# A change to a kernel

A Trainium2 kernel in raw Bass. Each change is traced through the code before it is run; then its result is given, and at the end why.

## The inputs

From the reference program:

~~~python
kernel_name = 'mk_seq_preln_d1_jaxref_r4_92ee07'
_drawn_inputs = setup_inputs
def setup_inputs(seed: int=0):
    np.random.seed(seed)
    _w = jnp.asarray
    def _L0_attn_setup():
        import jax, jax.numpy as jnp
        import numpy as np
        B, L, IN_DIM = (4, 512, 256)
        H, D = (16, 64)
        OUT_DIM = 256
        key = jax.random.key(seed)
        k1, k2, k3 = jax.random.split(key, 3)
        inputs = jax.random.normal(k1, (B, L, IN_DIM), dtype=jnp.float32)
        W_qkv = jax.random.normal(k2, (IN_DIM, 3 * H * D), dtype=jnp.float32) * IN_DIM ** (-0.5)
        W_out = jax.random.normal(k3, (H * D, OUT_DIM), dtype=jnp.float32) * (H * D) ** (-0.5)
        return {'inputs': inputs, 'W_qkv': W_qkv, 'W_out': W_out}
    _L0_attn_in = _L0_attn_setup()
    def _L0_ffn_setup():
        import jax, jax.numpy as jnp
        import numpy as np
        ALPHA = 1.0
        key = jax.random.key(seed)
        ks = jax.random.split(key, 7)
        B, S, IN, OUT = (8, 2048, 256, 256)
        RANK, DDIM, UDIM = (4, 100, 50)
        return {'hidden_states': jax.random.normal(ks[0], (B, S, IN), dtype=jnp.float32), 'W': jax.random.normal(ks[1], (OUT, IN), dtype=jnp.float32) * 0.02, 'b': jax.random.normal(ks[2], (OUT,), dtype=jnp.float32) * 0.02, 'lora_down': jax.random.normal(ks[3], (RANK, DDIM), dtype=jnp.float32) * 0.1, 'lora_up': jax.random.normal(ks[4], (UDIM, RANK), dtype=jnp.float32) * 0.1, 'down_aux': jax.random.normal(ks[5], (DDIM, IN), dtype=jnp.float32) * 0.03, 'up_aux': jax.random.normal(ks[6], (OUT, UDIM), dtype=jnp.float32) * 0.03}
    _L0_ffn_in = _L0_ffn_setup()
    _d = {'L0_attn_inputs': _L0_attn_in['inputs'], 'L0_attn_W_qkv': _L0_attn_in['W_qkv'], 'L0_attn_W_out': _L0_attn_in['W_out'], 'L0_ffn_W': _L0_ffn_in['W'], 'L0_ffn_b': _L0_ffn_in['b'], 'L0_ffn_lora_down': _L0_ffn_in['lora_down'], 'L0_ffn_lora_up': _L0_ffn_in['lora_up'], 'L0_ffn_down_aux': _L0_ffn_in['down_aux'], 'L0_ffn_up_aux': _L0_ffn_in['up_aux']}
    _x0 = _d['L0_attn_inputs']
    _d['L0_attn_inputs'] = jax.random.normal(jax.random.fold_in(jax.random.key(seed), 1), (2, 2048, 256), dtype=_x0.dtype)
    del _x0
    return _d
def setup_inputs(seed=0):
    import zlib
    import numpy as np
    out = dict(_drawn_inputs(seed))
    spreads = {}
    factors = {'L0_ffn_b': 2.939,
     'L0_ffn_lora_down': 3.004,
     'L0_ffn_lora_up': 3.341,
     'L0_ffn_down_aux': 3.105,
     'L0_ffn_up_aux': 3.089}
    for name, (base, spread) in spreads.items():
        noise = np.random.default_rng([zlib.crc32(name.encode()), seed]).standard_normal(out[name].shape)
        drawn = base * np.exp(spread * noise) if base else spread * noise
        out[name] = jnp.asarray(drawn.astype(out[name].dtype))
    for name, factor in factors.items():
        out[name] = (out[name] * factor).astype(out[name].dtype)
    return out
~~~

## The kernel

This version passes the check below. Parts that the changes do not touch are left out, as marked.

~~~python
from contextlib import ExitStack
import concourse.bass as bass
from concourse import mybir
P = 128
F32 = mybir.dt.float32
F32R = mybir.dt.float32r
BF16 = mybir.dt.bfloat16
ALU = mybir.AluOpType
ACT = mybir.ActivationFunctionType
AX = mybir.AxisListType
HEADS = 16
TILE = 512
NB = TILE // P
# ... lines 14 to 16 left out
LOADS = 2
# ... lines 18 to 33 left out
def wait_apart(eng, sem, value, other, least):
    value = value if isinstance(value, int) else eng.to_reg(value)
    eng.wait_ge(other, least)
    eng.wait_ge(sem, value)
# ... lines 38 to 70 left out
def project_qkv(nc, x, w_qkv, q_t, k_t, v, consts, lead, L):
# ... lines 72 to 75 left out
    QK = 2 * hd // P
    VH = hd // TILE
# ... lines 78 to 83 left out
    D = P // 2
# ... lines 85 to 87 left out
    head = lambda h: slice(h * D, (h + 1) * D)
# ... lines 89 to 92 left out
    chunk_at, diff_at, after = {}, {}, (0, 0)
# ... lines 94 to 99 left out
        after = (T, g)
# ... lines 101 to 104 left out
    with ctx:
# ... lines 106 to 142 left out
        def sink(T, g):
# ... lines 144 to 146 left out
            nb, half = divmod(g - QK, VH)
            return v[bass.ds(T * TILE + nb * P, P), half * TILE:(half + 1) * TILE]
        with nc.Block() as block:
            @block.sync
            def _(sp):
# ... lines 152 to 180 left out
                def place_first_max():
                    sp.wait_ge(lead["max_rows_ready"], 1)
                    sp.wait_ge(lead["shift_cleared"], 1)
                    for h in range(2):
                        for i, rows in enumerate((max_high, max_low)):
                            sp.dma_start(shift[h * D + i:h * D + i + 1, :].rearrange("o (b i) -> o b i", i=P),
# ... lines 187 to 209 left out
            def _(pe):
# ... lines 211 to 218 left out
                def group(T, u, g, first=False):
# ... lines 220 to 224 left out
                    for c in range(C):
                        for a, b in (("hi", "hi"), ("lo", "hi"), ("hi", "lo")):
# ... lines 227 to 230 left out
                            else:
                                nb, half = divmod(g - QK, VH)
                                lhs = xt[:, c, nb * P:(nb + 1) * P]
                                rhs = w[:, c, 2 * hd + half * TILE:2 * hd + (half + 1) * TILE]
# ... lines 235 to 237 left out
                def chunk_products(k):
# ... lines 239 to 248 left out
                    if diagonal:
                        for side in range(2):
                            cols = slice(width - P + side * D, width - P + (side + 1) * D)
# ... lines 252 to 394 left out
            def _(pool):
                make_constants(nc, pool, consts, constants)
                nc.gpsimd.memset(shift[:], 0.0).then_inc(lead["shift_cleared"], 1)
                for p in range(LOADS):
                    for which in range(2):
                        pool.wait_ge(lead["split_hi"], 2 * p + which + 1)
                        for half in range(PIECE_TILES):
                            part = slice(p * PIECE + half * TILE, p * PIECE + (half + 1) * TILE)
                            lo, hi = (q_lo, q_hi) if which else (k_lo, k_hi)
                            nc.gpsimd.tensor_tensor(lo[:, part], raw[:, p, which, half * TILE:(half + 1) * TILE],
# ... lines 405 to 431 left out
def attention(nc, q_t, k_t, v, o_t, r_t, w_out, batches, scale, consts, lead, tail):
    hd, tokens = q_t.shape
    L = tokens // batches
    D = hd // HEADS
    assert 2 * D == P and batches == 2
    PAIRS = HEADS // 2
    TI = L // TILE
    KB = L // P
    PIECE = L // LOADS
    units = [(t, j) for t in range(TI) for j in range(NB * (t + 1))]
# ... lines 442 to 448 left out
    plan = plan_chunks(chunks, NB, TI, PIECE // P)
# ... lines 450 to 452 left out
    DIAG = NB * TI
    LAST_ITEM = 2 * PAIRS - 1
    RING = 3
    starts = {NB * t * (t + 1) // 2: t for t in range(TI)}
    def late_tile(n, s, previous):
# ... lines 458 to 460 left out
        return [(n, t - 1)] if t else [(n - 1, TI - 1)]
    def ring_uses(following):
        uses = []
        for s in range(0, U, 2):
# ... lines 465 to 468 left out
            if s in starts:
                uses.append(("denom", (starts[s] - 1) % TI))
# ... lines 471 to 481 left out
        before = {}
# ... lines 483 to 510 left out
                    sum_pool_read[n, t] = dve_ops
                sum_ready[n, t] = dve_ops
            elif j:
                pool_adds += 1
                freed[n, s] = ("pool", pool_adds)
                if j == 1:
                    freed[n, s - 1] = ("pool", pool_adds)
                pool_done[n, t] = pool_adds
    AHEAD = 2
    PR = 8
    LOS = 2 * TI
    assert U % PR == 0 and U % 2 == 0 and LOS == len(LO_SLOTS)
    head = lambda h: slice(h * D, (h + 1) * D)
    late_keys = lambda h, side: consts["late_keys"][head(h), side + 1 - h, :]
    early_queries = lambda h, side: consts["early_queries"][head(h), side + 1 - h, :]
    ctx = ExitStack()
    with ctx:
        sb = lambda name, shape, dt=F32: ctx.enter_context(nc.sbuf_tensor("b_" + name, shape, dt))
        ps = lambda name, shape: ctx.enter_context(nc.psum_tensor("b_" + name, shape, F32))
        sem = lambda name: ctx.enter_context(nc.semaphore("b_" + name))
        tail["dve_ops"] = dve_ops
        split = [lead["split"], sb("split1", [P, 4, L], F32R)]
        k_hi, k_lo, q_hi, q_lo = ([split[u][:, i, :] for u in range(2)] for i in range(4))
        shift = [lead["shift"], sb("shift1", [P, L], BF16)]
        v_in = [lead["v_in"], sb("v_in1", [P, KB, P])]
        raw = [lead["raw"][:, i, :, :] for i in range(LOADS)]
        probs = [sb(f"probs{i}", [P, 2, TILE]) for i in range(PR)]
        sum_pool = sb("sum_pool", [P, 2, TILE])
        o_raw, o_norm, recip, sum_dve = tail["o_raw"], tail["o_norm"], tail["recip"], tail["sum_dve"]
        den_row, den_spread, recip_spread = tail["den_row"], tail["den_spread"], tail["recip_spread"]
        KC = hd // P
        parts = [slice(p * KC // PARTS, (p + 1) * KC // PARTS) for p in range(PARTS)]
        wo_halves = [slice(0, KC // 2), slice(KC // 2, KC)]
        WO_SLOTS = (4, 5)
        PART_SLOTS = [12 + 3 * p for p in range(PARTS)]
        part_max, neg_max = lead["part_max"], lead["neg_max"]
        max_high, max_low = lead["max_high"], lead["max_low"]
        scores = [ps(f"scores{i}", [P, 2, TILE]) for i in range(2)]
        ring = ps("ring", [P, RING, TILE])
        o_acc = ps("o_acc", [P, TILE])
        raw_loaded = lead["raw_loaded"]
        v_loaded = [lead["v_loaded"], sem("v_loaded1")]
        shift_cleared = lead["shift_cleared"]
        split_hi, split_lo = lead["split_hi"], lead["split_lo"]
        chunk_made, chunk_reduced = lead["chunk_made"], lead["chunk_reduced"]
        neg_max_ready, max_turned, max_rows_ready = lead["neg_max_ready"], lead["max_turned"], lead["max_rows_ready"]
        max_placed = [lead["max_placed"], sem("max_placed1")]
        scores_made = sem("scores_made")
        exp_done = sem("exp_done")
        pv_done = sem("pv_done")
        pool_added = sem("pool_added")
        o_copied, o_ready, o_stored = tail["o_copied"], tail["o_ready"], tail["o_stored"]
        dve_added, denom_made = tail["dve_added"], tail["denom_made"]
        den_copied, den_moved, inverted = tail["den_copied"], tail["den_moved"], tail["inverted"]
        inverse_stored, recip_loaded = tail["inverse_stored"], tail["recip_loaded"]
        wo_loaded = sem("wo_loaded")
        def split_diff(eng, vec, m, u, i):
            part, which = divmod(i, 2)
            p, half = divmod(part, TI // LOADS)
            cols = slice(part * TILE, (part + 1) * TILE)
            inner = slice(half * TILE, (half + 1) * TILE)
            lo, hi = (q_lo, q_hi) if which else (k_lo, k_hi)
            eng.wait_ge(split_hi, m * 2 * LOADS + 2 * p + which + 1)
            vec.tensor_tensor(lo[u][:, cols], raw[p][:, which, inner], halves(hi[u][:, cols]),
                              ALU.subtract).then_inc(split_lo, 1)
        with nc.Block() as block:
            @block.sync
            def _(sp):
                def load_piece(item, p):
                    pair, b = item
                    cols = slice(b * L + p * PIECE, b * L + (p + 1) * PIECE)
                    for i, src in enumerate((k_t, q_t)):
                        sp.dma_start(raw[p][:, i, :], src[bass.ds(pair * P, P), cols]).then_inc(raw_loaded[p], 16)
                def load_v(item):
                    pair, b = item
                    src = v[b * L:(b + 1) * L, bass.ds(pair * P, P)].rearrange("(j p) c -> p j c", p=P)
                    sp.dma_start(v_in[b][:], src).then_inc(v_loaded[b], 16)
                def store_o(n, item, t):
                    pair, b = item
                    wait_apart(sp, o_ready, n * TI + t + 1 + 2, o_stored, 1)
# ... lines 591 to 601 stand in the diff
                    for h in range(2):
                        sp.dma_start(recip[h * D:(h + 1) * D, :], r_t[t, h:h + 1, :].broadcast_to([D, TILE])
                                     ).then_inc(recip_loaded, 16)
                def load_first_o(first, past):
                    sp.wait_ge(split_lo, LOS * (LAST_ITEM + 1))
                    sp.wait_ge(o_stored, 16 * TI * LAST_ITEM + 1)
                    for p in range(first, past):
                        ks = parts[p]
                        sp.dma_start(tail["o_in"][0][:, ks, :], o_t[ks.start * P:ks.stop * P, 0:TILE].rearrange(
                            "(k p) t -> p k t", p=P)).then_inc(tail["first_loaded"][p], 16)
                def load_second_o():
                    sp.dma_start(tail["o_in"][1][:], o_t[:, TILE:2 * TILE].rearrange("(k p) t -> p k t", p=P)
                                 ).then_inc(tail["o_loaded"][1], 16)
                def place_max(m, u):
                    wait_apart(sp, max_rows_ready, m + 1, shift_cleared, 2)
                    for h in range(2):
                        for i, rows in enumerate((max_high, max_low)):
                            sp.dma_start(shift[u][h * D + i:h * D + i + 1, :].rearrange("o (b i) -> o b i", i=P),
                                         rows[h * KB:(h + 1) * KB, :]).then_inc(max_placed[u], 16)
                def item(pair, u, following, second, previous=True):
                    n = pair * 2 + u
                    nxt = (pair + u, 1 - u)
                    if following:
                        wait_apart(sp, pv_done, n * U + 1 + PR, o_stored, 1)
                        load_v(nxt)
                    if previous:
                        invert(n - 1, TI - 1)
                        store_o(n - 1, (pair - 1 + u, 1 - u), TI - 1)
                    if not following:
                        load_first_o(0, 2)
                    invert(n, 0)
                    store_o(n, (pair, u), 0)
                    for p in range(LOADS):
                        if second:
                            wait_apart(sp, split_lo, (n + 1) * LOS + (p + 1) * (LOS // LOADS), o_stored, 1)
                            load_piece((pair + 1, u), p)
                        if not following:
                            if p == 0:
                                load_first_o(2, PARTS)
                            else:
                                load_second_o()
                        invert(n, p + 1)
                        store_o(n, (pair, u), p + 1)
                    if following:
                        place_max(n + 1, 1 - u)
                sp.sem_inc(o_stored, 1)
                for of_engine in lead["stored"]:
                    for of_stage in of_engine:
                        sp.wait_ge(of_stage, lead["all_stored"])
                sp.dma_start(consts["wo_raw"][:], w_out.rearrange("(k p) n -> p k n", p=P)).then_inc(wo_loaded, 16)
                for n in range(2 * PAIRS):
                    item(n // 2, n % 2, n < LAST_ITEM, n + 1 < LAST_ITEM, n > 0)
            @block.tensor
            def _(pe):
                def score_unit(n, u, s):
                    t, j = units[s]
                    if s == 0:
                        pe.wait_ge(split_lo, n * LOS + LOS)
                        pe.wait_ge(max_placed[u], (n - u) * 32 + 64)
                    pe.wait_ge(exp_done, n * U + s + 1)
                    off = off_of(t, j)
                    lo = min(off, TILE - 2 * P)
                    queries = slice(t * TILE + lo, (t + 1) * TILE)
                    keys = slice(j * P, (j + 1) * P)
                    diagonal = j >= NB * t
                    for h in range(2):
                        nc.tensor.matmul(scores[s % 2][:, h, lo:TILE], consts["first_rows"][head(h), :],
                                         shift[u][head(h), queries], start=True, stop=False)
                    for term, (a, b) in enumerate(((k_hi, q_hi), (k_hi, q_lo), (k_lo, q_hi))):
                        for h in range(2):
                            last = nc.tensor.matmul(scores[s % 2][:, h, lo:TILE], a[u][head(h), keys],
                                                    b[u][head(h), queries], start=False,
                                                    stop=(term == 2 and not diagonal))
                    if diagonal:
                        for side in range(2):
                            cols = slice(off + side * D, off + (side + 1) * D)
                            for h in range(2):
                                last = nc.tensor.matmul(scores[s % 2][:, h, cols], late_keys(h, side),
                                                        consts["pick"][head(h), :], start=False, stop=(side == 1))
                    last.then_inc(scores_made, 1)
                def ring_free(n, before):
                    for (kind, which), i, back in before:
# ... lines 684 to 687 left out
                        else:
                            pe.wait_ge(den_copied, (n + back) * TI + which + 2 - (TI if which == TI - 1 else 0))
                def chunk_products(u, k, rowwise):
# ... lines 691 to 698 left out
                    if diagonal:
                        for side in range(2):
                            cols = slice(width - P + side * D, width - P + (side + 1) * D)
# ... lines 702 to 714 left out
                def pv_unit(n, u, s):
                    t, j = units[s]
                    off = off_of(t, j)
                    if s == 0:
                        pe.wait_ge(v_loaded[u], (n - u) * 8 + 16)
                    if j == 0:
                        pe.wait_ge(o_copied, n * TI + t + 1)
                    pe.wait_ge(exp_done, n * U + s + 1 + 2)
                    for h in range(2):
                        last = nc.tensor.matmul(o_acc[head(h), off:], v_in[u][:, j, head(h)],
                                                probs[s % PR][:, h, off:], start=(j == 0), stop=(j == NB * t + NB - 1))
                    last.then_inc(pv_done, 1)
                def denominators(n, t, now, before):
                    pe.wait_ge(dve_added, sum_ready[n, t])
                    ring_free(now, before)
                    denom = ring[:, ring_banks["denom", t][0], :]
                    for c in range(4):
                        h, half = divmod(c, 2)
                        cols = slice(half * DEN, (half + 1) * DEN)
                        last = nc.tensor.matmul(denom[c * P // 4:(c + 1) * P // 4, 0:DEN], consts["ones"][:, 0:P // 4],
                                                sum_dve[t % 2][:, h, cols], start=True, stop=True)
                    last.then_inc(denom_made, 1)
                def item(pair, u, following, previous=True):
                    n = pair * 2 + u
                    for s in range(0, U, 2):
                        places = plan[s // 2] if following else ((), (), ())
                        assert s + AHEAD < U or not any(places)
                        for e in range(2):
                            ahead = s + e + AHEAD
                            if ahead < U:
                                for k in places[e]:
                                    chunk(n + 1, 1 - u, k)
                                score_unit(n, u, ahead)
                            elif following:
                                score_unit(n + 1, 1 - u, ahead - U)
                        for k in places[2]:
                            chunk(n + 1, 1 - u, k)
                        if following and s // 2 == LAST_CHUNK_PAIR:
                            turn_max(n + 1)
                        for e in range(2):
                            pv_unit(n, u, s + e)
                        for late in late_tile(n, s, previous):
                            denominators(*late, n, ring_before[following]["denom", late[1]])
                pe.sem_inc(pv_done, PR)
                for s in range(AHEAD):
                    score_unit(0, 0, s)
                for n in range(2 * PAIRS):
                    item(n // 2, n % 2, n < LAST_ITEM, n > 0)
            @block.scalar
            def _(act):
                def split_copy(u, p, which, loads):
                    cols = slice(p * PIECE, (p + 1) * PIECE)
                    if which == 0:
                        act.wait_ge(raw_loaded[p], loads)
                        nc.scalar.copy(k_hi[u][:, cols], raw[p][:, 0, :]).then_inc(split_hi, 1)
                    else:
                        nc.scalar.copy(q_hi[u][:, cols], raw[p][:, 1, :]).then_inc(split_hi, 1)
                def exponentials(n, s):
                    t, j = units[s]
                    off = off_of(t, j)
                    act.wait_ge(scores_made, n * U + s + 1)
                    act.wait_ge(pv_done, n * U + s + 1)
                    if (n, s) >= (0, PR):
                        adder, count = freed[(n, s - PR) if s >= PR else (n - 1, s - PR + U)]
                        act.wait_ge(dve_added if adder == "dve" else pool_added, count)
                    nc.scalar.activation(probs[s % PR][:, :, off:], scores[s % 2][:, :, off:], ACT.Exp,
                                         scale=scale).then_inc(exp_done, 1)
                def copy_o(n, t):
                    slot = [s for s, (a, _) in enumerate(units) if a == t][-1]
                    act.wait_ge(pv_done, n * U + slot + 1 + PR)
                    act.wait_ge(o_ready, n * TI + t + 1)
                    nc.scalar.copy(o_raw[t % 2][:], o_acc[:]).then_inc(o_copied, 1)
                def weights_high(i):
                    ks = wo_halves[i]
                    act.wait_ge(wo_loaded, 16)
                    act.wait_ge(scores_made, LAST_ITEM * U)
                    nc.scalar.copy(tail["wo_hi"][:, ks, :], consts["wo_raw"][:, ks, :]).then_inc(tail["w_hi_ready"], 1)
                def first_high(p):
                    act.wait_ge(tail["first_loaded"][p], 16)
                    act.wait_ge(scores_made, LAST_ITEM * U)
                    nc.scalar.copy(tail["o_hi"][:, parts[p], :], tail["o_in"][0][:, parts[p], :]).then_inc(tail["o_hi_ready"], 1)
                def copy_denominators(n, t):
                    act.wait_ge(denom_made, n * TI + t + 1)
# ... lines 798 to 803 stand in the diff
                        if (n, s) == (0, 2):
                            for of_engine in lead["stored"]:
                                for of_stage in of_engine:
                                    act.wait_ge(of_stage, lead["all_stored"])
                        exponentials(n, s)
                        if s == 0 and following:
                            act.wait_ge(scores_made, n * U + 1)
                        for late in late_tile(n, s - 1, previous):
                            copy_o(*late)
                        for late in late_tile(n, s - 3, previous):
                            copy_denominators(*late)
                        if following:
                            for p in range(LOADS):
                                for which in range(2):
                                    if HI_SLOTS[p][which] == s:
                                        split_copy(1 - u, p, which, (n + 2) * 32)
                        else:
                            if s in WO_SLOTS:
                                weights_high(WO_SLOTS.index(s))
                            if s in PART_SLOTS:
                                first_high(PART_SLOTS.index(s))
                act.sem_inc(exp_done, 2)
                act.sem_inc(o_copied, 1)
                act.sem_inc(den_copied, 1)
                act.sem_inc(den_moved, 1)
                for n in range(2 * PAIRS):
                    item(n // 2, n % 2, n < LAST_ITEM, n > 0)
                copy_o(LAST_ITEM, TI - 1)
            @block.vector
            def _(dve):
                def reduce_chunk(m, k, rowwise, turn):
                    ib, c = chunks[k]
                    width = min(TILE, (ib + 1) * P - c * TILE)
                    dve.wait_ge(chunk_made, m * CH + turn + 1)
                    for h in range(2):
                        nc.vector.tensor_reduce(part_max[:, h, ib, c:c + 1], rowwise[h][:, 0:width], AX.X,
                                                ALU.max).then_inc(chunk_reduced, 1)
                def finish_max(m):
                    dve.wait_ge(chunk_reduced, (m + 1) * 2 * CH)
                    nc.vector.tensor_reduce(neg_max[:, 0:2 * KB].rearrange("p (h b) -> p h b", h=2), part_max[:],
                                            AX.X, ALU.max, negate=True).then_inc(neg_max_ready, 1)
                def take_rows(m):
                    dve.wait_ge(max_turned, m + 1)
                    turned = ring[:, ring_banks["turn", 0][0], 0:P]
                    nc.vector.tensor_copy(max_high[:], turned).then_inc(lead["max_high_ready"], 1)
                    dve.wait_ge(lead["max_high_ready"], m + 1)
                    nc.vector.tensor_tensor(max_low[:], turned, max_high[:], ALU.subtract).then_inc(max_rows_ready, 1)
                def add_unit(n, s):
                    t, j = units[s]
                    d = j - NB * t
                    off = max(d, 0) * P
                    if j == first_dve(n, t) and d < 0:
                        return
                    dve.wait_ge(exp_done, n * U + s + 1 + 2)
                    if j == first_dve(n, t) + 1 and first_dve(n, t) < NB * t:
                        nc.vector.tensor_tensor(sum_dve[t % 2][:], probs[(s - 1) % PR][:], probs[s % PR][:],
                                                ALU.add).then_inc(dve_added, 1)
                        return
                    if j == first_dve(n, t) and t == 0:
                        nc.vector.tensor_copy(sum_dve[t % 2][:], probs[s % PR][:]).then_inc(dve_added, 1)
                        return
                    if j == first_dve(n, t):
                        dve.wait_ge(pool_added, pool_done[n, t])
                        nc.vector.tensor_tensor(sum_dve[t % 2][:], sum_pool[:], probs[s % PR][:],
                                                ALU.add).then_inc(dve_added, 1)
                        return
                    dve.wait_ge(dve_added, dve_before[n, s])
                    nc.vector.tensor_tensor(sum_dve[t % 2][:, :, off:], sum_dve[t % 2][:, :, off:], probs[s % PR][:, :, off:],
                                            ALU.add).then_inc(dve_added, 1)
                    if d == NB - 1 and first_dve(n, t) < NB * t:
                        dve.wait_ge(dve_added, dve_before[n, s] + 1)
                        dve.wait_ge(pool_added, pool_done[n, t])
                        nc.vector.tensor_tensor(sum_dve[t % 2][:], sum_dve[t % 2][:], sum_pool[:], ALU.add
                                                ).then_inc(dve_added, 1)
                def weights_low(i):
                    ks = wo_halves[i]
                    dve.wait_ge(tail["w_hi_ready"], i + 1)
                    dve.wait_ge(pv_done, LAST_ITEM * U + PR)
                    nc.vector.tensor_tensor(tail["wo_lo"][:, ks, :], consts["wo_raw"][:, ks, :], halves(tail["wo_hi"][:, ks, :]),
                                            ALU.subtract).then_inc(tail["w_lo_ready"], 1)
                def first_low(p):
                    dve.wait_ge(tail["o_hi_ready"], p + 1)
                    nc.vector.tensor_tensor(tail["o_lo"][:, parts[p], :], tail["o_in"][0][:, parts[p], :],
# ... lines 887 to 892 stand in the diff
                    for s, (t, j) in enumerate(units):
                        places = plan[s // 2] if following else ((), (), ())
                        for here in places[1:] if s % 2 else places[:1]:
                            for k in here:
                                reduce_chunk(n + 1, k, [ring[:, bank, :] for bank in ring_banks["chunk", k]],
                                             turn_of[k])
                        if following and s == 2 * LAST_CHUNK_PAIR:
                            finish_max(n + 1)
                        if following and s == 2 * LAST_CHUNK_PAIR + 1:
                            take_rows(n + 1)
                        if dve_adds(n, s):
                            add_unit(n, s)
                        for late in late_tile(n, s - 5, previous):
                            reciprocals(*late)
                        if not following and s - 1 in WO_SLOTS:
                            weights_low(WO_SLOTS.index(s - 1))
                        if not following and s - 1 in PART_SLOTS:
                            first_low(PART_SLOTS.index(s - 1))
                for n in range(2 * PAIRS):
                    item(n // 2, n % 2, n < LAST_ITEM, n > 0)
            @block.gpsimd
            def _(pool):
                def normalise(n, t):
                    pool.wait_ge(recip_loaded, (n * TI + t + 1) * 32)
                    pool.wait_ge(o_copied, n * TI + t + 2)
                    pool.wait_ge(o_stored, (n * TI + t) * 16 + 1)
                    nc.gpsimd.tensor_tensor(o_norm[:], o_raw[t % 2][:], recip[:], ALU.mult).then_inc(o_ready, 1)
                def item(pair, u, following, previous=True):
                    n = pair * 2 + u
                    for s, (t, j) in enumerate(units):
                        if j and not dve_adds(n, s):
                            pool.wait_ge(exp_done, n * U + s + 1 + 2)
                            if j == 1:
                                pool.wait_ge(dve_added, sum_ready[n, t - 1])
                                first = probs[(s - 1) % PR][:]
                            else:
                                pool.wait_ge(pool_added, freed[n, s - 1][1])
                                first = sum_pool[:]
                            nc.gpsimd.tensor_tensor(sum_pool[:], first, probs[s % PR][:], ALU.add
                                                    ).then_inc(pool_added, 1)
                        if following and s in LO_SLOTS:
                            split_diff(pool, nc.gpsimd, n + 1, 1 - u, LO_SLOTS.index(s))
                        for late in late_tile(n, s - (10 if following else 6), previous):
                            normalise(*late)
                pool.sem_inc(o_ready, 2)
                nc.gpsimd.memset(shift[1][:], 0.0).then_inc(shift_cleared, 1)
                for n in range(2 * PAIRS):
                    item(n // 2, n % 2, n < LAST_ITEM, n > 0)
def project_and_ffn(nc, x, o_t, r_t, bias, ffn_weights, out, consts, tail):
    w_t, down_t, up_t, down_aux, up_aux_t = ffn_weights
    rank, udim = up_t.shape
    ddim = down_aux.shape[0]
    tokens, cin = x.shape
    hd = o_t.shape[0]
    KC = hd // P
    C = cin // P
    tiles = tokens // TILE
    ctx = ExitStack()
    with ctx:
        sb = lambda name, shape, dt=F32: ctx.enter_context(nc.sbuf_tensor("c_" + name, shape, dt))
        sem = lambda name: ctx.enter_context(nc.semaphore("c_" + name))
        w_in = sb("w_in", [P, C, cin])
        down = sb("down", [ddim, rank])
        aux = sb("aux", [ddim, cin])
        up = sb("up", [rank, udim])
        up_aux = sb("up_aux", [udim, cin])
        d_sb = sb("d_sb", [rank, cin])
        t_sb = sb("t_sb", [udim, cin])
        w_ffn_t = sb("w_ffn_t", [P, C, cin])
        wo_raw = consts["wo_raw"]
        wo_hi, wo_lo = tail["wo_hi"], tail["wo_lo"]
        bias_rows = sb("bias_rows", [P, cin])
        o_in = tail["o_in"]
        o_hi = [tail["o_hi"], sb("o_hi1", [P, KC, TILE], F32R)]
        o_lo = [tail["o_lo"], sb("o_lo1", [P, KC, TILE], F32R)]
        x_in = [sb(f"x_in{u}", [P, NB, cin]) for u in range(2)]
        x1 = [sb(f"x1{u}", [P, NB, cin]) for u in range(2)]
        x1b = [sb(f"x1b{u}", [P, NB, cin]) for u in range(2)]
        x_norm = [sb(f"x_norm{u}", [P, NB, cin]) for u in range(2)]
        out_sb = [sb(f"out_sb{u}", [P, NB, cin]) for u in range(2)]
# ... lines 973 to 1012 left out
        with nc.Block() as block:
            @block.sync
            def _(sp):
# ... lines 1016 to 1036 left out
                def finish_last_o():
                    sp.wait_ge(tail["den_copied"], o_tiles + 1)
                    for c in range(4):
                        h, half = divmod(c, 2)
                        sp.dma_start(tail["den_spread"][half * P // 2:(half + 1) * P // 2, h, :],
                                     tail["den_row"][c * P // 4:c * P // 4 + 1, :].rearrange("o (p i) -> o p i", i=NB)
                                     ).then_inc(tail["den_moved"], 16)
                    sp.wait_ge(tail["inverted"], o_tiles)
                    sp.dma_start(r_t[last_t].rearrange("h (p i) -> p h i", i=NB), tail["recip_spread"][:]
                                 ).then_inc(tail["inverse_stored"], 16)
                    sp.wait_ge(tail["inverse_stored"], o_tiles * 16)
# ... lines 1048 to 1051 left out
                    sp.dma_start(o_t[hd - P:hd, tokens - TILE:tokens], tail["o_norm"][:]).then_inc(tail["o_stored"], 16)
# ... lines 1053 to 1064 left out
                sp.wait_ge(tail["o_stored"], 16 * o_tiles + 1)
# ... lines 1066 to 1074 left out
            def _(pe):
# ... lines 1076 to 1115 left out
                for c in range(4):
                    h, half = divmod(c, 2)
                    cols = slice(half * DEN, (half + 1) * DEN)
# ... lines 1119 to 1129 left out
                pe.wait_ge(tail["den_copied"], o_tiles + 1)
# ... lines 1131 to 1135 left out
            def _(act):
# ... lines 1137 to 1149 left out
                act.wait_ge(tail["den_moved"], (o_tiles - 1) * 64 + 1)
                nc.scalar.copy(tail["den_row"][:], last_denom).then_inc(tail["den_copied"], 1)
# ... lines 1152 to 1163 left out
            def _(dve):
# ... lines 1165 to 1207 left out
                dve.wait_ge(tail["den_moved"], o_tiles * 64 + 1)
                nc.vector.reciprocal(tail["recip_spread"][:], tail["den_spread"][:]).then_inc(tail["inverted"], 1)
# ... lines 1210 to 1220 left out
            def _(pool):
# ... lines 1222 to 1224 left out
                pool.wait_ge(tail["o_stored"], (o_tiles - 1) * 16 + 1)
# ... lines 1226 to 1236 left out
def attend(nc, rows, w_qkv, w_out, bias, ffn_weights, out_rows, drams, batches, length, scale, consts):
    q_t, k_t, v, o_t, r_t = drams
    with ExitStack() as ctx:
# ... lines 1240 to 1259 left out
        with ExitStack() as later:
# ... lines 1261 to 1264 left out
            tail = {
# ... lines 1266 to 1269 left out
                "den_row": sb("den_row", [P, DEN]),
                "den_spread": sb("den_spread", [P, 2, NB]),
# ... lines 1272 to 1281 left out
            for name in ("den_copied", "den_moved", "inverted", "inverse_stored", "recip_loaded", "o_ready", "o_stored",
# ... lines 1283 to 1337 left out
~~~

## The check

Each version is built for the chip and then run in the instruction-level simulator with its race detector on. The run must end, and the outputs must be finite and agree with the reference within bounds. A version can fail by a data race, a semaphore race, a deadlock, NaN or inf, wrong values, a read of memory that it has not written, or a refusal by the build. The simulator fills memory that was never written with NaN and refuses most reads of bytes that still belong to an earlier tile. The race detector takes semaphore waits and drains, with what follows from them, as order. Queue order serves between TensorE's matmuls and transposes, except in the row-tile case below; on another engine it does not order a compute instruction's write after an earlier compute instruction's read, whatever the distance. It also counts as data races, when nothing orders them, two engines on one PSUM bank and 32-partition quadrant, reads included; two matmuls from different row tiles of one tiling mode into one bank and quadrant; and two Pool instructions in which different Q7 cores both read or both write the same 16 partitions, the cores being counted from each operand's start partition. A wait on an engine's compute instruction covers its earlier compute instructions. Most reads of SBUF or PSUM bytes last written under another tensor's name are refused, padding included.

## Change 1, to the kernel above

~~~diff
--- before.py
+++ after.py
@@ -591,11 +591,6 @@
                     cols = slice(b * L + t * TILE, b * L + (t + 1) * TILE)
                     sp.dma_start(o_t[bass.ds(pair * P, P), cols], o_norm[:]).then_inc(o_stored, 16)
                 def invert(n, t):
-                    wait_apart(sp, den_copied, n * TI + t + 2, o_stored, 1)
-                    for c in range(4):
-                        h, half = divmod(c, 2)
-                        sp.dma_start(den_spread[half * D:(half + 1) * D, h, :], den_row[c * P // 4:c * P // 4 + 1, :].rearrange(
-                            "o (p i) -> o p i", i=NB)).then_inc(den_moved, 16)
                     wait_apart(sp, inverted, n * TI + t + 1, o_stored, 1)
                     sp.dma_start(r_t[t].rearrange("h (p i) -> p h i", i=NB), recip_spread[:]).then_inc(inverse_stored, 16)
                     wait_apart(sp, inverse_stored, (n * TI + t + 1) * 16, o_stored, 1)
@@ -798,6 +793,11 @@
                     act.wait_ge(den_moved, (n * TI + t) * 64 + 1)
                     denom = ring[:, ring_banks["denom", t][0], 0:DEN]
                     nc.scalar.copy(den_row[:], denom).then_inc(den_copied, 1)
+                    act.wait_ge(den_copied, n * TI + t + 2)
+                    for c in range(4):
+                        h, half = divmod(c, 2)
+                        act.dma_start(den_spread[half * D:(half + 1) * D, h, :], den_row[c * P // 4:c * P // 4 + 1, :].rearrange(
+                            "o (p i) -> o p i", i=NB)).then_inc(den_moved, 16)
                 def item(pair, u, following, previous=True):
                     n = pair * 2 + u
                     for s, (t, j) in enumerate(units):
@@ -887,6 +887,8 @@
                                             halves(tail["o_hi"][:, parts[p], :]), ALU.subtract).then_inc(tail["o_lo_ready"], 1)
                 def reciprocals(n, t):
                     dve.wait_ge(den_moved, (n * TI + t + 1) * 64 + 1)
+                    if n * TI + t:
+                        dve.wait_ge(inverse_stored, (n * TI + t) * 16)
                     nc.vector.reciprocal(recip_spread[:], den_spread[:]).then_inc(inverted, 1)
                 def item(pair, u, following, previous=True):
                     n = pair * 2 + u
~~~

### Trace

1. Hunks, in order.
 - Sync `invert`: drops the `den_copied` wait and the four `den_row` → `den_spread` DMAs (+16 each on `den_moved`). It keeps the `inverted` wait, the `r_t` store and the `inverse_stored` wait.
 - Scalar `copy_denominators`: after its copy, waits for its own `den_copied`, then issues those four DMAs.
 - Vector `reciprocals`: adds a wait on `inverse_stored` when the tile index is nonzero.

 Below, k = n*TI + t. TI is 4 (L 2048, TILE 512), U is 40, and `starts` is {0:0, 4:1, 12:2, 24:3}.

2. Are the moved DMAs legal and counted right? The Trainium skill's DMA page allows plain copies from the Scalar queue, and both buffers are SBUF. `act.sem_inc(den_copied, 1)` makes copy k bring the count to k+2, the value in `act.wait_ge(den_copied, n * TI + t + 2)`. So the DMA reads a finished `den_row`. Copy k first waits `den_moved >= k*64+1`, meaning every earlier group has landed, so `den_row` is not overwritten early and two groups never mix in `den_moved`. This closes.

3. Does the new Vector wait protect `recip_spread`? Reciprocal k overwrites what store k-1 reads. `inverse_stored >= k*16` means stores 0..k-1 are complete. For k=0 there is no earlier store. For k=1 the value is 16, and for k=62 it is 992. The old protection ran through Sync's order and is replaced by this wait. Closed.

4. Can that wait deadlock? Store k-1 needs `inverted >= k`, given by reciprocal k-1, which is earlier on Vector. Sync reached the old DMA k only after waiting for the same store, so Vector depended on the same Sync progress before. Scalar's self-wait follows the copy that meets it. No new cycle appears.

5. What left with the removed block? On Sync, DMA k into `den_spread` came after `invert(k-1)` had waited `inverted >= k`, so reciprocal k-1 had finished reading `den_spread`. Scalar now waits `denom_made >= k+1`, `den_moved >= k*64+1` and `den_copied >= k+2`. None is `inverted`, and `den_moved` shows only that write k-1 landed, not that its reader finished. Does another chain order reciprocal k-1 before DMA k?

6. Chain through the sums: `denominators` waits `dve_added >= sum_ready[n, t]`. A wait on a Vector instruction covers its earlier ones, so the slots decide. `reciprocals` runs at slot start+5: slot 5 for (n-1,3), 9 for (n,0), 17 for (n,1), 29 for (n,2). Tile sums end at slots 3, 11, 23 and 39.
 - t=1: reciprocal (n,0) at 9 precedes the sum at 11. Ordered.
 - t=2: 17 precedes 23. Ordered.
 - t=3: 29 precedes 39. Ordered, though the last item's final tile is handled by the tail.
 - t=0, n≥1: the sum of (n,0) ends at slot 3, but reciprocal (n-1,3) comes at slot 5. Not ordered by this chain.

7. Other chains for t=0, for example n=1, k=4. Scalar issues DMA 4 at slot 7. DMA 3 was issued at slot 3, and Vector reads it at slot 5.
 - `copy_o(1,0)` waits `o_ready >= 5`; with the initial 2 that is three normalisations, tiles 0..2. It covers reciprocal 2, not 3.
 - `exponentials(1, s)` through s=7 waits `freed` for item 0's slots 32..39, all before.
 - PE makes scores 6 and 7 and the denominators of (1,0) in its iteration s=4. Chunks PE makes there are reduced at Vector slot 5, and at slot 5 `reduce_chunk` stands before `reciprocals(*late)`. So even a `chunk_reduced` wait in the omitted part of `ring_free` would not cover the reciprocal. Vector's slot-6 reductions concern chunks of a later PE iteration.
 - Sync's loads for item 1's V and K/Q were issued in item 0, before `invert(0,3)`; `place_max(1)` likewise. Nothing there carries `inverted >= 4`.

 So DMA 4 writes `den_spread` with nothing ordering it after reciprocal 3's read. This recurs at each item boundary.

8. Remaining place, the tail: `finish_last_o` still issues its DMAs from Sync, which waited `inverted` for the preceding tile in attention. The final reciprocal has no `inverse_stored` wait, but Sync waited for the prior store before issuing those DMAs, and `den_moved` carries it. Closed.

9. Weighing: counts, legality and progress hold. The one fault is the write-after-read on `den_spread` between Scalar's DMA for (n,0), n≥1, and Vector's reciprocal for (n-1,3). Values may survive in practice, because Vector probably runs in time, but the detector needs an order and none exists. The forecast is a data race, first at item 1.

Verdict before the run: it fails with a data race (chance of passing: 6 in 100).

### Result

The version failed with a data race.

~~~text
RaceCondition: Single-core race (core 0)
WRITE(g_den_spread) without proper synchronization with prior op READ(g_den_spread) which is DVE instruction #415, but this WRITE is only synchronized with DVE instructions through #412. The current op is SDMA packets on HWDGE queue of Activation (qActDynamicHW) engines 0,1,2,3,4,5,6,7,8,9,10,11,12,13,14,15 (#16 on engine 0).
Prior Instruction I-20954 : DVE Reciprocal wait:S[g_inverse_stored]>=48 out=[dt.float32@g_recip_spread_set:[[8, 128], [1, 8]]] in=[dt.float32@g_den_spread_set:[[8, 128], [1, 8]]]  update:S[g_inverted]++1
Current Instruction I-17621 : ACT DMACopy wait:S[g_den_copied]>=6 out=[dt.float32@g_den_spread_set:[[8, 64], [1, 1], [1, 4]]] in=[dt.float32@g_den_row_set:[[256, 1], [4, 64], [1, 4]]] queue=qActDynamicHW mode=Copy oob_is_err=True cce_op=AluOpType.bypass single_packet=False ant_dge_precooked=False  update:S[g_den_moved]+=16
~~~

## Trying a fix

Step 7 found it. `g_den_copied` >= 6 marks the writing DMA as k = 4, tile (1,0); `g_inverse_stored` >= 48 marks the reader as reciprocal 3, DVE #415, while the write is synchronized only through #412. Scalar needs `inverted` >= k before its DMAs.

~~~diff
--- before.py
+++ after.py
@@ -795,4 +795,6 @@
                     nc.scalar.copy(den_row[:], denom).then_inc(den_copied, 1)
                     act.wait_ge(den_copied, n * TI + t + 2)
+                    if n * TI + t:
+                        act.wait_ge(inverted, n * TI + t)
                     for c in range(4):
                         h, half = divmod(c, 2)
~~~

Reciprocal k-1 makes `inverted` reach k, so its read precedes DMA k; reciprocal k's increment needs that DMA and stays behind the wait. The risk is a deadlock at t = 0: Scalar at slot 7 awaits Vector's slot 5. `denom_made` has already put PE past the chunks due there, and reciprocal 4n-1 needs only DMA 4n-1 and store 4n-2, both earlier. Left-out lines and a race hidden so far are the remaining doubt. Chance of passing: 90 in 100.

The patched version passed the check.

The pass confirms that the wait on `inverted` cures the fault and that no deadlock or second race shows; the patched version was not run on a chip. The wait stands after `den_copied` is raised, so only the DMAs and Scalar's later work are held; the DMAs stay on Scalar. In the forecast "needs only" is false: reciprocal 4n-1 also stands behind Vector's earlier `reduce_chunk` and `add_unit` waits.

## Why change 1 failed

A DMA's write must be synchronised with a compute instruction's prior read of the same bytes, by the check's rule. Before the change, Sync had already passed `wait_apart(sp, inverted, n * TI + t + 1, o_stored, 1)` for the preceding tile. `den_moved` shows that data landed, not that it was read. The Trainium skill's architecture page calls unsynchronised access to the same memory a real hazard, so a chip is exposed too when Vector lags; not run.

The trace in hindsight. The forecast before the first run was right, by the right cause. Steps 5 to 7 decided it, and the patched version's pass bears out their conclusion.

Step 7 has one false detail: "Sync's loads for item 1's V and K/Q were issued in item 0". `load_piece((pair + 1, u), p)` in item 0 loads item 2's K/Q; of item 1's loads only V's is there. Neither load is ordered after reciprocal 3, so the conclusion stands.

The body of `ring_free` is partly left out; #412 settles that it gives no cover at the reported pair. That the race recurs at later item boundaries was traced; the failing run stopped at the first. No second fault showed.

To carry over. When a DMA that refills a buffer moves to another issuing queue, list the waits the old queue had passed and check that the new queue's waits, with what follows from them, cover the earlier readers of the buffer. Test every tile boundary, since a chain that orders tiles within an item can fail at the first tile of the next.
